# A change to a kernel

A Trainium2 kernel in raw Bass. Each change is traced through the code before it is run; then its result is given, and at the end why.

## The inputs

From the reference program:

~~~python
kernel_name = 'mk_perceiver_d1_seqx_r2_ac9f15'
~~~

The reference program's inputs, by name, type and shape:

~~~text
x: float32 [1, 256, 2048]
ctx_4096: float32 [1, 25088, 2048]
L0_attn_Wq: float32 [2048, 64, 32]
L0_attn_bq: float32 [64, 32]
L0_attn_Wk: float32 [2048, 64, 8]
L0_attn_bk: float32 [64, 8]
L0_attn_Wv: float32 [2048, 64, 8]
L0_attn_bv: float32 [64, 8]
L0_ffn_W_base: float32 [2048, 2048]
L0_ffn_b_base: float32 [2048]
L0_ffn_W_gate: float32 [8, 2048]
L0_ffn_A: float32 [8, 16, 2048]
L0_ffn_B: float32 [8, 2048, 16]
~~~

## The kernel

This version passes the check below. Parts that the changes do not touch are left out, as marked.

~~~python
from contextlib import ExitStack
import concourse.bass as bass
from concourse import mybir
F32 = mybir.dt.float32
U32 = mybir.dt.uint32
ALU = mybir.AluOpType
ACT = mybir.ActivationFunctionType
AX = mybir.AxisListType
F32R = mybir.dt.float32r
BF16 = mybir.dt.bfloat16
P = 128
BANK = 512
LN_EPS = 1e-5
# ... lines 14 to 19 stand in the diff
OUT_BANK = 6
def perceiver_block(nc, x, ctx, wq, bq, wk, bk, wv, bv, w_base, b_base, w_gate, lora_a, lora_b, out):
    _, TOK, DIM = x.shape
    KEYS = ctx.shape[1]
    DH, HEADS = bq.shape
    KVH = bk.shape[1]
    REP = HEADS // KVH
    EXPERTS, RANK, _ = lora_a.shape
    OUTF = w_base.shape[0]
    TT = TOK // P
    DC = DIM // P
    KB = 512
    KT = KB // P
    NB = KEYS // KB
    PIECES = 4
# ... lines 35 to 38 left out
    FB = OUTF // KB
    OCT = P // 8
    SQ = 32
    QR = P // SQ
    QF = DIM // QR
    RG = KB // SQ
    HALF = QF // 2
    CH = DC // 2
    RING_CH = 4
    RING_TR = 4
    LEAD = 3
    AHEAD = 3
    assert TT == 2 and QKC == BANK and ER == P and NB * KB == KEYS and NB % 2 == 1 and DIM == PIECES * BANK
    X_GROUPS = TT * DC // 4
    G_X0 = 0
    G_PT = G_X0 + X_GROUPS
    G_X1 = G_PT + TT * NB
    G_A = G_X1 + X_GROUPS
# ... lines 57 to 60 left out
    X_START = (G_X0, G_X1)
# ... lines 62 to 66 left out
    PC = QKC // P
# ... lines 68 to 81 left out
    with ExitStack() as stack:
        def sem(name):
            return stack.enter_context(nc.semaphore(name))
# ... lines 85 to 90 left out
        def put(at, name, shape, dt=F32):
            return nc.alloc_sbuf_tensor_at(name, shape, dt, offset=at)
        def sb(name, shape, dt=F32):
            size = 4
            for n in shape[1:]:
                size *= n
            return put(room(size), name, shape, dt)
        KIB = 1024
        at_raw = room(16 * KIB)
        at_quart = room(32 * KIB)
        at_hi = room(32 * KIB)
        at_lo = room(32 * KIB)
        at_chunk = room(16 * KIB)
# ... lines 104 to 109 stand in the diff
        tr = put(at_tr, "tr", [P, RING_TR, KB])
        ch_hi = put(at_chunk, "ch_hi", [P, RING_CH, KB], F32R)
        ch_lo = put(at_chunk + 8 * KIB, "ch_lo", [P, RING_CH, KB], F32R)
        probs = put(at_probs, "probs", [P, TT, KB])
        pt_hi = put(at_probs + 4 * KIB, "pt_hi", [P, TT, KT, P], F32R)
        pt_lo = put(at_probs + 8 * KIB, "pt_lo", [P, TT, KT, P], F32R)
        wq_in = put(at_probs + 12 * KIB, "wq_in", [P, DIM])
        wq_out = put(at_probs + 20 * KIB, "wq_out", [P, QKC])
        win = put(at_probs + 12 * KIB, "win", [P, P // SQ, DIM // QR])
        stage = put(at_probs + 20 * KIB, "stage", [P, 4 * P])
        stage2 = put(at_probs + 12 * KIB, "stage2", [P, 4 * P])
        stages = (stage, sb("stage_b", [P, 4 * P]))
        at_b = room(8 * KIB)
        b_nat = put(at_b, "b_nat", [P, DC, ER])
        x1_sum = put(at_b, "x1_sum", [P, TT, QKC])
        scrap = put(at_b + 4 * KIB, "scrap", [P, TT, QKC])
        at_acc = room(16 * KIB)
        acc = put(at_acc, "acc", [P, TT, DIM])
        more_hi = put(at_acc, "more_hi", [P, RING_CH, KB], F32R)
        more_lo = put(at_acc + 8 * KIB, "more_lo", [P, RING_CH, KB], F32R)
        xt_hi = sb("xt_hi", [P, DC, TOK], F32R)
# ... lines 131 to 136 stand in the diff
        x_nat = put(at_quart, "x_nat", [P, TT, DIM])
        side_rows = put(at_quart + 16 * KIB, "side_rows", [P, DIM])
        w_rows = (put(at_quart + 24 * KIB, "w_rows0", [P, KT, BANK]), put(at_probs + 12 * KIB, "w_rows1", [P, KT, BANK]),
                  put(at_raw, "w_rows2", [P, KT, BANK]), put(at_raw + 8 * KIB, "w_rows3", [P, KT, BANK]))
        a_nat = put(at_quart + 24 * KIB, "a_nat", [P, DIM])
        k_nat = put(at_probs, "k_nat", [P, TT, 3, QKC], BF16)
        q_nat = put(at_quart, "q_nat", [P, TT, 3, QKC], BF16)
        qk_rest = put(at_quart + 6 * KIB, "qk_rest", [P, TT, QKC])
# ... lines 145 to 155 left out
        v_dup = put(at_lo, "v_dup", [P, TT, KVH, 2, DH])
        att_t = put(at_lo, "att_t", [P, 4, 4, P])
        scrap2 = put(at_lo, "scrap2", [P, TT, QKC])
        o_norm = put(at_lo + 8 * KIB, "o_norm", [P, KVH, P])
        b_t = put(at_lo + 12 * KIB, "b_t", [P, OUTF])
        b_base_all = put(at_lo + 20 * KIB, "b_base_all", [P, OUTF])
# ... lines 162 to 169 left out
        neg_max = sb("neg_max", [P, 2, TT])
        blk_max = sb("blk_max", [P, TT])
        alpha = sb("alpha", [P, 2, TT])
        row_sum = sb("row_sum", [P, TT])
        denom = sb("denom", [P, TT])
        denom_s = sb("denom_s", [P, TT])
        stats = sb("stats", [P, TT, 4, 6])
        mean_var = sb("mean_var", [P, TT, 2])
        var_eps = sb("var_eps", [P, TT])
        std = sb("std", [P, TT])
        ln_a = sb("ln_a", [P, TT])
        ln_b = sb("ln_b", [P, TT])
        late_at = [at_lo + 28 * KIB]
        late_end = at_lo + 32 * KIB
        def late(name, shape, dt=F32):
# ... lines 185 to 191 left out
        att_max = late("att_max", [P, 2, 8])
        att_rs = late("att_rs", [P, 2, 32])
        gate_m = late("gate_m", [P, TT])
        gate_e = late("gate_e", [P, TT, EXPERTS])
        gate_s = late("gate_s", [P, TT])
        gate_r = late("gate_r", [P, TT])
        gate_p = late("gate_p", [P, TT, EXPERTS])
        top8 = late("top8", [P, TT, 8])
        top_i = late("top_i", [P, TT, 8], U32)
        top_f = late("top_f", [P, TT, 2])
        top_s = late("top_s", [P, TT])
        top_w = late("top_w", [P, TT, 2])
        pick = late("pick", [P, TT, 2, EXPERTS])
        route = late("route", [P, TT, EXPERTS])
        hw = late("hw", [P, TT, ER])
        hw_t = late("hw_t", [P, TT, P])
        late_at = [at_probs + KIB * 4]
        late_end = at_probs + KIB * 8
        o_sum = late("o_sum", [P, TT, 2])
        o_mean = late("o_mean", [P, TT])
        mean4 = late("mean4", [P, TT])
        cross = late("cross", [P, TT])
        square = late("square", [P, TT])
        shift = late("shift", [P, TT])
        var3 = late("var3", [P, TT])
        lg = late("lg", [P, TT, EXPERTS])
        ln3_a = late("ln3_a", [P, TT])
        ln3_b = late("ln3_b", [P, TT])
        warm = late("warm", [P, 4])
        ps = stack.enter_context(nc.psum_tensor("ps", [P, 8, BANK], F32))
        qk_dram = nc.dram_tensor("qk_dram", (2, 3, KVH, TOK, DH), BF16)
        wq_dram = nc.dram_tensor("wq_dram", (DIM, QKC), F32)
        wt_dram = nc.dram_tensor("wt_dram", (DC, P, OUTF), F32)
        wp_dram = nc.dram_tensor("wp_dram", (PC, P, OUTF), F32)
# ... lines 226 to 231 stand in the diff
        wq_loaded = sem("wq_loaded")
        wq_half = sem("wq_half")
        wq_summed = sem("wq_summed")
        wq_stored = sem("wq_stored")
        group_done = sem("group_done")
        hi_drained = sem("hi_drained")
        lo_drained = sem("lo_drained")
        plain_done = sem("plain_done")
        plain_drained = sem("plain_drained")
        nat_hi_ready = sem("nat_hi_ready")
        nat_ready = [sem(f"nat_ready{j}") for j in range(PIECES)]
        chunk_transposed = sem("chunk_transposed")
# ... lines 244 to 249 left out
        xhat_ready = sem("xhat_ready")
# ... lines 251 to 257 left out
        out_ready = sem("out_ready")
# ... lines 259 to 308 left out
        wk_rows = wk.rearrange("(a c i) d h -> a i c (d h)", a=QR, i=SQ)
        wv_rows = wv.rearrange("(a c i) d h -> a i c (d h)", a=QR, i=SQ)
        wq_rows = wq_dram.rearrange("(a c i) n -> a i c n", a=QR, i=SQ)
# ... lines 312 to 315 left out
        class Turn:
            def __init__(self, i, step, off=0):
                self.i, self.step, self.off, self.parity = i, step, off, (1 + step) % 2
                self.first = isinstance(i, int) and i < 0
                self.last = isinstance(i, int) and 2 * i + 1 + step == NB - 1
                self.over = isinstance(i, int) and 2 * i + 1 + step == NB
                self.second = isinstance(i, int) and 2 * i + 1 + step == 1
            def times(self, n, plus=0):
# ... lines 324 to 329 stand in the diff
            return SCORE_BANK + v - PIECES if by_tiles and v >= PIECES else OUT_BANK + v % 2
        FIRST = Turn(-1, 1)
        START = (Turn(0, 0), Turn(0, 1))
        PAIRS = (NB - 3) // 2
        WQ_PAIRS = DC // 2
        LAST_M = PAIRS - WQ_PAIRS
        assert LAST_M == OUTF // P - 1
        REST = (Turn(PAIRS, 0), Turn(PAIRS, 1))
# ... lines 338 to 343 left out
        def in_w_pairs(eng, work):
            with eng.Fori(0, PAIRS - WQ_PAIRS) as m:
                for step in range(2):
                    work(Turn(m, step, WQ_PAIRS), m)
        block = stack.enter_context(nc.Block())
        @block.sync
        def _(sp):
            def load_rows(j, src):
# ... lines 352 to 360 stand in the diff
            def load_in_chunks(to, src, a, done):
                sp.dma_start(to.rearrange("p (c a i) -> p a c i", a=QR, i=SQ)[:, a],
                             src[:, a * QF:(a + 1) * QF].rearrange("p (c i) -> p c i", i=SQ)).then_inc(done, 16)
            def load_win(m):
                for a in range(QR):
                    sp.dma_start(win[a * SQ:(a + 1) * SQ],
                                 w_base[bass.ds(m * P, P), a * QF:(a + 1) * QF].rearrange("(r j) x -> j r x", j=SQ)
                                 ).then_inc(win_loaded, 16)
            def store_turned(m, k):
                sp.wait_ge(win_turned, m * 5 + k + 1)
                if k < 4:
                    to, of = wt_dram[4 * k:4 * k + 4, :, bass.ds(m * P, P)], stages[k % 2]
                else:
                    to, of = wp_dram[:, :, bass.ds(m * P, P)], stage2
                sp.dma_start(to.rearrange("c p o -> p c o"), of[:].rearrange("p (c o) -> p c o", c=4)).then_inc(wt_stored[k], 16)
            for t in range(TT):
                for half in range(2):
# ... lines 378 to 386 stand in the diff
            def next_block(turn, m=None):
                step = turn.step if m is not None else None
                quarter = ctx_quarter
# ... lines 390 to 403 stand in the diff
                    sp.wait_ge(nat_ready[j], turn.times(1, 1))
                    load_rows(j + 2, ctx_rows(turn.times(KB), j + 2))
                    if j == 0 and step == 1:
                        store_turned(m, 4)
                if step == 0:
                    store_turned(m, 2)
                if step == 1:
# ... lines 411 to 422 stand in the diff
            sp.wait_ge(wq_stored, 16 * DC)
            load_win(0)
            in_w_pairs(sp, next_block)
            def load_expert(e):
                sp.dma_start(b_nat[:, :, e * RANK:(e + 1) * RANK],
                             lora_b[e].rearrange("(o p) r -> p o r", p=P)).then_inc(b_loaded, 16)
            next_block(REST[0], LAST_M)
            for e in range(EXPERTS // 2):
                load_expert(e)
            def load_w_rows(j, src):
                for a in range(QR):
                    sp.dma_start(w_rows[j][a * SQ:(a + 1) * SQ], src[a][:, 4 * j:4 * j + 4, :]).then_inc(w_rows_loaded[j], 16)
            last_row0 = REST[1].times(KB)
            sp.wait_ge(chunk_transposed, DC * (NB - 1) + CH)
            store_turned(LAST_M, 3)
            for j in range(2):
                sp.wait_ge(nat_ready[j + 2], NB - 1)
                load_rows(j, ctx_rows(last_row0, j))
# ... lines 441 to 443 left out
            sp.wait_ge(chunk_transposed, DC * NB)
# ... lines 445 to 448 left out
            sp.wait_ge(nat_ready[0], NB)
            load_rows(2, ctx_rows(last_row0, 2))
            store_turned(LAST_M, 4)
            sp.wait_ge(nat_ready[1], NB)
            load_rows(3, ctx_rows(last_row0, 3))
# ... lines 454 to 456 left out
            for j in range(2, PIECES):
                sp.wait_ge(nat_ready[j], NB)
# ... lines 459 to 461 left out
            for a in range(QR):
                load_in_chunks(side_rows[64:64 + EXPERTS, :], w_gate, a, gate_loaded)
            for n, rows in ((1, wq_rows), (2, wv_rows)):
                for j in range(PIECES):
                    sp.wait_ge(nat_ready[j], NB + n)
                    load_w_rows(j, rows)
# ... lines 468 to 472 left out
            def heads_back(w, to, parts):
                sp.wait_ge(qk_stored, TT * (2 - w) * 16)
                for k, part in enumerate(parts):
                    for t in range(TT):
                        at = P // TT * t + KVH * k
                        sp.dma_start(to[at:at + KVH], qk_dram[w, part, :, t * P:(t + 1) * P]).then_inc(qk_back, 16)
            store_qk(0, 1, k_nat)
            sp.wait_ge(nat_ready[0], NB + 3)
            for a in range(QR):
                load_in_chunks(a_nat[:], lora_a.rearrange("e r d -> (e r) d"), a, a_loaded)
            sp.wait_ge(nat_ready[1], NB + 3)
            heads_back(1, k_t, K_PARTS)
            store_qk(1, 0, q_nat)
            for j in range(2, PIECES):
                sp.wait_ge(nat_ready[j], NB + 3)
# ... lines 488 to 490 left out
            for i in range(FB * TT):
                ob, t = i // TT, i % TT
                sp.wait_ge(y_ready, i + 1)
                sp.dma_start(out_dram[:, t, ob * KB:(ob + 1) * KB], x2_b[:, t, ob * KB:(ob + 1) * KB]).then_inc(stored, 16)
            sp.wait_ge(stored, 16 * FB * TT)
        @block.gpsimd
        def _(pool):
            pool.memset(ident[:, :], 0.0).then_inc(consts_set, 1)
            pool.memset(ones[:, :], 1.0).then_inc(consts_set, 1)
            pool.iota(iota8[:, :], [[1, EXPERTS]], base=0, channel_multiplier=0,
                      allow_small_or_imprecise_dtypes=True).then_inc(consts_set, 1)
# ... lines 502 to 504 left out
            pool.wait_ge(consts_set, 3)
            pool.affine_select(out=ident[:, :], in_=ident[:, :], compare_op=ALU.not_equal, fill=1.0,
                               base=0, pattern=[[-1, P]], channel_multiplier=1).then_inc(consts, 1)
            for t in range(TT):
                pool.memset(acc[:, t, :], 0.0).then_inc(acc_updated, 1)
            def lo_piece(j, ready):
                pool.wait_ge(nat_hi_ready, ready)
                for t in range(KT):
                    last = pool.tensor_tensor(nat_lo[:, j, t], raw[:, j % 2, t], nat_hi[:, j, t].bitcast(F32), ALU.subtract)
                last.then_inc(nat_ready[j], 1)
            def split_block(turn, pieces=range(PIECES)):
# ... lines 516 to 521 stand in the diff
                    pool.dma_start(wq_in[:], wq[bass.ds(i * (2 * P) + step * P, P)].rearrange("p d h -> p (d h)")
                                   ).then_inc(wq_loaded, 16)
                    split_block(Turn(i, step), range(2))
                    pool.wait_ge(wq_loaded, i * 32 + 16 * step + 16)
                    pool.tensor_tensor(w4[:, :, 0], w4[:, :, 0], w4[:, :, 1], ALU.add).then_inc(wq_half, 1)
                    pool.tensor_tensor(w4[:, :, 2], w4[:, :, 2], w4[:, :, 3], ALU.add).then_inc(wq_half, 1)
                    pool.wait_ge(wq_half, i * 4 + 2 * step + 2)
                    pool.tensor_tensor(wq_out[:], w4[:, :, 0], w4[:, :, 2], ALU.add).then_inc(wq_summed, 1)
# ... lines 530 to 548 left out
            for j in range(PIECES - 1):
# ... lines 550 to 552 left out
                last.then_inc(nat_ready[j], 1)
            def load_base(w):
                if w < BASE_W:
                    of = wt_dram[w % DC, :, w // DC * KB:(w // DC + 1) * KB]
                else:
                    of = wp_dram[w % PC, :, (w - BASE_W) // PC * KB:((w - BASE_W) // PC + 1) * KB]
# ... lines 559 to 571 left out
            pool.wait_ge(xhat_ready, 2 * TT)
            pool.wait_ge(lo_drained, G_A)
            def sums(src, out, rows, before):
                quads = src[rows].rearrange("p (n j) -> p n j", j=REP)
                first, second = half_sum[0][rows], half_sum[1][rows]
                pool.tensor_tensor(first, quads[:, :, 0], quads[:, :, 1], ALU.add).then_inc(a_summed, 1)
                pool.tensor_tensor(second, quads[:, :, 2], quads[:, :, 3], ALU.add).then_inc(a_summed, 1)
                pool.wait_ge(a_summed, before + 2)
                for c in range(PC):
                    cols = slice(c * P, (c + 1) * P)
                    to = out[rows, cols].rearrange("p (a b g) -> p b a g", a=QR, b=PC)
                    pool.tensor_tensor(to, first[:, cols].rearrange("p (b a g) -> p b a g", a=QR, b=PC),
                                       second[:, cols].rearrange("p (b a g) -> p b a g", a=QR, b=PC),
                                       ALU.add).then_inc(a_summed, 1)
                pool.wait_ge(a_summed, before + 2 + PC)
            pool.wait_ge(gate_loaded, 16 * QR)
            sums(side_rows, gate_sum, slice(64, 64 + EXPERTS), 0)
            pool.wait_ge(a_loaded, 16 * QR)
# ... lines 590 to 599 left out
            def add_bias(piece):
                t, cols = piece // FB, slice(piece % FB * KB, (piece % FB + 1) * KB)
# ... lines 602 to 612 left out
        def _(act):
            def bank4(bank):
                return ps[:, bank, :].rearrange("p (a m) -> p a m", a=4)
            def hi_group(g, bank, dst, src):
                act.wait_ge(group_done, g + 1)
                act.copy(dst, src).then_inc(hi_drained, 1)
            def plain_group(h, dst):
                act.wait_ge(plain_done, h + 1)
                act.copy(dst, bank4(PLAIN_BANK + h % 2)).then_inc(plain_drained, 1)
            def hi_x_tile(g0, tile):
                for k in range(tile * X_GROUPS // TT, (tile + 1) * X_GROUPS // TT):
                    hi_group(g0 + k, k % X_RING, xt_hi[:, (k % 4) * 4:(k % 4) * 4 + 4, (k // 4) * P:(k // 4 + 1) * P],
                             bank4(k % X_RING))
            def hi_chunk(number, c):
                act.wait_ge(chunk_transposed, number + 1)
                if not isinstance(number, int) or number >= RING_CH:
                    act.wait_ge(chunk_used, number + 1 - RING_CH)
# ... lines 630 to 633 left out
            def hi_piece(j, loads, free, users):
                act.wait_ge(raw_loaded[j], loads)
                if users is not None:
                    act.wait_ge(users, free)
                act.copy(nat_hi[:, j], raw[:, j % 2]).then_inc(nat_hi_ready, 1)
            def softmax(turn, q):
                new, old = 1 - turn.parity, turn.parity
                act.wait_ge(max_ready, turn.times(TT, q + 1))
                act.activation(probs[:, q, :], ps[:, SCORE_BANK + TT * new + q, :], ACT.Exp,
                               bias=neg_max[:, new, q:q + 1],
                               accum_out=row_sum[:, q:q + 1]).then_inc(probs_ready, 1)
                act.activation(alpha[:, new, q:q + 1], neg_max[:, old, q:q + 1], ACT.Exp,
                               bias=neg_max[:, new, q:q + 1], scale=-1.0).then_inc(alpha_ready, 1)
            def probs_group(turn, q):
                hi_group(turn.times(TT, G_PT + q - TT), q, pt_hi[:, q], bank4(q))
# ... lines 649 to 677 stand in the diff
            for turn in START:
                iteration(turn)
            in_pairs(act, iteration)
            in_w_pairs(act, lambda turn, m: iteration(turn))
            for turn in REST:
                iteration(turn)
            end = Turn(NB // 2, 0)
            for q in range(TT):
                softmax(end, q)
            late_row_piece(end, 2)
            for q in range(TT):
                probs_group(end, q)
            late_row_piece(end, 3)
# ... lines 691 to 694 left out
            def wk_piece(j):
                w_piece(0, j, out_ready, 8 * (NB - 1) + PIECES + j + 1)
# ... lines 697 to 704 left out
            hi_x_tile(G_X1, 0)
# ... lines 706 to 708 left out
            hi_x_tile(G_X1, 1)
            def first_parts(n, to):
                for t in range(TT):
                    act.wait_ge(qkv_done, n * TT + t + 1)
                    act.copy(to[:, t, 0].rearrange("p (g d) -> p g d", g=KVH),
                             ps[:, QKV_BANKS[n] + t, :].rearrange("p (d g) -> p g d", g=KVH)).then_inc(qk_part1, 1)
            def second_parts(n, to):
                for t in range(TT):
                    act.wait_ge(qk_rested, n * TT + t + 1)
                    act.copy(to[:, t, 1], qk_rest[:, t]).then_inc(qk_part2, 1)
# ... lines 719 to 725 left out
            def keep_base(ob):
# ... lines 727 to 730 left out
                act.activation(base_x[:, 0, ob * KB:(ob + 1) * KB], ps[:, 0, :], ACT.Copy,
# ... lines 732 to 745 left out
            src = ps[:, QKV_BANKS[2], :].rearrange("p (d g) -> p g d", g=KVH)
            act.copy(v_dup[:, 0, :, 0, :], src).then_inc(v_copied[0], 1)
            act.copy(v_dup[:, 0, :, 1, :], src).then_inc(v_copied[0], 1)
            def v_group(k):
                t, half = k // 2, k % 2
                act.wait_ge(plain_done, H_V + k + 1)
                for j in range(2):
                    rows, col = slice(DH * j, DH * (j + 1)), (KVH + 1) * j + 4 * half
                    tokens = bank4(PLAIN_BANK + k % 2)[rows].rearrange("p g (m j) -> p g m j", j=2)[:, :, :, j]
                    last = act.copy(v_t[rows, t, :, col:col + 4].rearrange("p m g -> p g m"), tokens)
                    if j == 1:
                        last.then_inc(plain_drained, 1)
            def exponent(o):
                act.wait_ge(att_shifted, o + 1)
                act.activation(att_e[:, o % 2, :], att_e[:, o % 2, :], ACT.Exp, scale=SCALE).then_inc(att_exped, 1)
            for w in range(RING_CH, PRE_W + RING_CH):
                hi_base(w)
                k = w - RING_CH
                if k in A_AFTER:
                    for g in A_AFTER[k]:
                        hi_group(G_A + g, G_A + g, ag_hi[:, 4 * g:4 * g + 4, 0:ER], bank4(MID_BANK + (G_A + g) % 2))
                if k == GATE_AFTER:
                    hi_group(G_GATE, G_GATE, ag_hi[:, :, ER:AG],
                             ps[:, MID_BANK + G_GATE % 2, 0:DC * EXPERTS].rearrange("p (c n) -> p c n", c=DC))
                if k == SUM_AFTER:
                    act.wait_ge(nat_ready[1], NB + 3)
                    hi_group(G_SUM, G_SUM, sum_hi[:, :, 0:ER], bank4(MID_BANK + G_SUM % 2))
                if k == GSUM_AFTER:
                    hi_group(G_GSUM, G_GSUM, sum_hi[:, :, ER:AG],
# ... lines 775 to 803 left out
            act.activation(warm[:, 0:1], ones[:, 0:1], ACT.Sqrt)
# ... lines 805 to 812 left out
            for t in range(TT):
                hi_group(G_OC + t, G_OC + t, oc_hi[:, :, t * P:(t + 1) * P], bank4(PLAIN_BANK + t))
# ... lines 815 to 819 left out
            act.activation(warm[:, 1:2], ones[:, 0:1], ACT.Exp)
            for w in range(MORE_W + RING_CH, MORE_W + RING_CH + EXP_AT):
                hi_base(w)
            for t in range(TT):
                act.wait_ge(gate_max, 1)
                act.activation(gate_e[:, t, :], lg[:, t, :], ACT.Exp, bias=gate_m[:, t:t + 1],
# ... lines 826 to 831 left out
        def _(dve):
# ... lines 833 to 838 left out
            def bank4(bank):
                return ps[:, bank, :].rearrange("p (a m) -> p a m", a=4)
            def lo_group(g, dst, src, hi):
                dve.wait_ge(hi_drained, g + 1)
                dve.tensor_tensor(dst, src, hi.bitcast(F32), ALU.subtract).then_inc(lo_drained, 1)
            def lo_x_tile(g0, tile):
                for k in range(tile * X_GROUPS // TT, (tile + 1) * X_GROUPS // TT):
                    c, t = slice((k % 4) * 4, (k % 4) * 4 + 4), slice((k // 4) * P, (k // 4 + 1) * P)
                    lo_group(g0 + k, xt_lo[:, c, t], bank4(k % X_RING), xt_hi[:, c, t])
# ... lines 848 to 857 left out
            def normalise(t, src, dst):
                to = dst[:, t, :].rearrange("p (c a i) -> p a c i", a=QR, i=SQ)
                from_ = src[:, t, :].rearrange("p (a c i) -> p a c i", a=QR, i=SQ)
                dve.tensor_scalar(to, from_, mean_var[:, t, 0:1], ln_a[:, t:t + 1],
                                  ALU.subtract, ALU.mult).then_inc(xhat_ready, 1)
            for t in range(TT):
                for i in range(4):
                    if i % 2 == 0:
                        dve.wait_ge(x_loaded[t][i // 2], 16)
                    last = dve.bn_stats(stats[:, t, i, :], x_in[:, t, i * 512:(i + 1) * 512])
                link(last)
                variance(t)
# ... lines 870 to 893 stand in the diff
                    dve.wait_ge(max_ready, turn.times(TT))
                    dve.wait_ge(scores_ready, turn.times(1))
                else:
                    dve.wait_ge(chunk_used, turn.times(DC))
                dve.tensor_reduce(blk_max[:, q:q + 1], ps[:, SCORE_BANK + TT * new + q, :], AX.X, ALU.max,
                                  negate=True).then_inc(blkmax_ready, 1)
                dve.wait_ge(blkmax_ready, turn.times(TT, q + 1 - TT))
                dve.tensor_tensor(neg_max[:, new, q:q + 1], neg_max[:, old, q:q + 1],
                                  blk_max[:, q:q + 1], ALU.min).then_inc(max_ready, 1)
            def rescale(turn):
                dve.wait_ge(acc_updated, turn.times(8, 2 - 8))
                dve.wait_ge(denom_ready, turn.times(1))
                dve.wait_ge(alpha_ready, turn.times(TT))
                dve.tensor_tensor(denom_s[:, :], denom[:, :], alpha[:, 1 - turn.parity, :], ALU.mult).then_inc(denom_scaled, 1)
                dve.wait_ge(denom_scaled, turn.times(1))
                dve.tensor_tensor(denom[:, :], denom_s[:, :], row_sum[:, :], ALU.add).then_inc(denom_ready, 1)
            def add_pieces(turn, vs):
                for v in vs:
                    dc, q = piece_of(v, turn.over)
                    piece = acc[:, q, dc * BANK:(dc + 1) * BANK]
                    dve.wait_ge(out_ready, turn.times(8, v + 1 - 8))
# ... lines 915 to 917 left out
            def add_late_piece(turn, v):
                dc, q = piece_of(v, False)
                piece = acc[:, q, dc * BANK:(dc + 1) * BANK]
                dve.wait_ge(out_ready, turn.times(8, v + 1 - 16))
                dve.scalar_tensor_tensor(piece, piece, alpha[:, turn.parity, q:q + 1], ps[:, out_bank(v, False), :],
                                         ALU.mult, ALU.add).then_inc(acc_updated, 1)
            def probs_group(turn, q):
                lo_group(turn.times(TT, G_PT + q - TT), pt_lo[:, q], bank4(q), pt_hi[:, q])
            ADD_AFTER = {9: 0, 11: 1, 13: 2, 15: 3, 17: 4}
            ADD_LATE_AFTER = {3: 5, 5: 6, 7: 7}
            def turn_win(m, k):
# ... lines 929 to 935 left out
                if k < 4:
                    src, dst = win[:].rearrange("p r (c i) -> p c r i", i=SQ)[:, 4 * k:4 * k + 4], stages[k % 2]
                else:
                    src, dst = stage[:].rearrange("p (r c i) -> p c r i", r=4, i=SQ), stage2
                dve.transpose(dst[:].rearrange("p (c r j) -> p c r j", c=4, j=SQ), src).then_inc(win_turned, 1)
            def iteration(turn, m=None):
                lagging = not turn.first and not turn.second
                if not turn.first:
                    for q in range(TT):
                        maximum(turn, q)
                for c in range(LEAD, DC if turn.last else DC + LEAD):
# ... lines 947 to 953 stand in the diff
                        add_late_piece(turn, ADD_LATE_AFTER[c])
                    if c == 7 and not turn.first:
                        probs_group(turn, 1)
                        rescale(turn)
                    if c in ADD_AFTER and not turn.first:
                        add_pieces(turn, (ADD_AFTER[c],))
                    if m is not None and (turn.step, c) in TURN_AFTER:
                        turn_win(m, TURN_AFTER[turn.step, c])
            iteration(FIRST)
# ... lines 963 to 996 left out
            lo_x_tile(G_X1, 0)
# ... lines 998 to 1000 left out
            def lo_w_piece(n, j):
                dve.wait_ge(nat_hi_ready, (NB + n) * PIECES + j + 1)
                dve.tensor_tensor(nat_lo[:, j], w_rows[j][:], nat_hi[:, j].bitcast(F32), ALU.subtract).then_inc(nat_ready[j], 1)
# ... lines 1004 to 1006 left out
            lo_x_tile(G_X1, 1)
# ... lines 1008 to 1024 left out
            def keep_base(ob):
# ... lines 1026 to 1029 left out
                dve.tensor_scalar(base_x[:, 1, ob * KB:(ob + 1) * KB], ps[:, 1, :], ln_b[:, 1:2], None,
# ... lines 1031 to 1044 left out
            src = ps[:, QKV_BANKS[2] + 1, :].rearrange("p (d g) -> p g d", g=KVH)
            dve.tensor_copy(v_dup[:, 1, :, 0, :], src).then_inc(v_copied[1], 1)
            dve.tensor_copy(v_dup[:, 1, :, 1, :], src).then_inc(v_copied[1], 1)
# ... lines 1048 to 1057 left out
            for w in range(RING_CH, PRE_W + RING_CH):
# ... lines 1059 to 1061 left out
                if k in A_AFTER:
                    for g in A_AFTER[k]:
                        lo_group(G_A + g, ag_lo[:, 4 * g:4 * g + 4, 0:ER], bank4(MID_BANK + (G_A + g) % 2),
                                 ag_hi[:, 4 * g:4 * g + 4, 0:ER])
                if k == GATE_AFTER:
                    lo_group(G_GATE, ag_lo[:, :, ER:AG],
                             ps[:, MID_BANK + G_GATE % 2, 0:DC * EXPERTS].rearrange("p (c n) -> p c n", c=DC), ag_hi[:, :, ER:AG])
                if k == SUM_AFTER:
                    lo_group(G_SUM, sum_lo[:, :, 0:ER], bank4(MID_BANK + G_SUM % 2), sum_hi[:, :, 0:ER])
                if k == GSUM_AFTER:
                    lo_group(G_GSUM, sum_lo[:, :, ER:AG],
# ... lines 1073 to 1110 left out
            for t in range(TT):
# ... lines 1112 to 1114 left out
                dve.tensor_scalar(oc_nat[:, t, :].rearrange("p (c a x) -> p a c x", c=PC, a=QR),
                                  o_nat[:, t, :].rearrange("p (a c x) -> p a c x", c=PC, a=QR),
                                  o_mean[:, t:t + 1], None, ALU.subtract).then_inc(oc_ready, 1)
            def lo_oc(t):
                lo_group(G_OC + t, oc_lo[:, :, t * P:(t + 1) * P], bank4(PLAIN_BANK + t), oc_hi[:, :, t * P:(t + 1) * P])
# ... lines 1120 to 1183 left out
            def with_base(ob):
                for t in range(TT):
                    piece = slice(ob * KB, (ob + 1) * KB)
                    link(dve.scalar_tensor_tensor(x2_b[:, t, piece], base_x[:, t, piece], ln3_a[:, t:t + 1], x2_b[:, t, piece],
                                                  ALU.mult, ALU.add))
            def result(ob):
                for t in range(TT):
                    piece = slice(ob * KB, (ob + 1) * KB)
# ... lines 1192 to 1205 left out
        def _(pe):
# ... lines 1207 to 1211 left out
            def group(g, bank, ins, back=RING):
                if not isinstance(g, int) or g >= back:
                    pe.wait_ge(lo_drained, g + 1 - back)
                for a, src in enumerate(ins):
                    last = pe.transpose(ps[:, bank, a * P:(a + 1) * P], src, ident[:, :])
                last.then_inc(group_done, 1)
            def x_groups(n, g0, src, tiles=range(TT)):
                for k in [k for k in range(X_GROUPS) if k // 4 in tiles]:
                    if k % 4 == 0:
                        pe.wait_ge(xhat_ready, TT * n + k // 4 + 1)
                    if k == 2 and n == 1:
                        pe.wait_ge(acc_updated, 8 * (NB - 1) + 2 + PIECES + 2)
                    group(g0 + k, k % X_RING, back=k + 1 if k < X_RING else X_RING, ins=
                          [src[:, k // 4, ((k % 4) * 4 + a) * P:((k % 4) * 4 + a + 1) * P] for a in range(4)])
            def x_part(part, c, t):
                return part[:, c, t * P:(t + 1) * P]
            def plain_group(h, ins):
                if h >= 2:
                    pe.wait_ge(plain_drained, h - 1)
                for a, src in enumerate(ins):
# ... lines 1232 to 1240 stand in the diff
                                   ch_hi[:, c % RING_CH, :], ch_lo[:, c % RING_CH, :], start=(c == 0), stop=(c == DC - 1))
                    if q == 0 and c == DC - 1:
                        last.then_inc(scores_ready, 1)
                last.then_inc(chunk_used, 1)
            def probs_group(turn, q):
                pe.wait_ge(probs_ready, turn.times(TT, q + 1 - TT))
                group(turn.times(TT, G_PT + q - TT), q, [probs[:, q, a * P:(a + 1) * P] for a in range(4)])
            def weighted_piece(turn, v):
                if v == 0:
                    pe.wait_ge(lo_drained, turn.times(TT, G_PT))
                dc, q = piece_of(v, turn.over)
                pe.wait_ge(nat_ready[dc], turn.times(1))
                if not (turn.over and v >= PIECES):
                    pe.wait_ge(acc_updated, turn.times(8, v + 1 - 8))
# ... lines 1255 to 1257 left out
                last.then_inc(out_ready, 1)
            def late_piece(turn, v):
                dc, q = piece_of(v, False)
                pe.wait_ge(nat_ready[dc], turn.times(1, -1))
                pe.wait_ge(acc_updated, turn.times(8, v + 1 - 16))
# ... lines 1263 to 1265 left out
                last.then_inc(out_ready, 1)
            def iteration(turn):
                lagging = not turn.first and not turn.second
                for c in range(DC):
                    chunk_scores(turn, c)
                    if c in LATE_AFTER and lagging:
                        late_piece(turn, LATE_AFTER[c])
                    if c in (2, 3) and not turn.first:
                        probs_group(turn, c - 2)
                    if c in PIECE_AFTER and not turn.first:
                        weighted_piece(turn, PIECE_AFTER[c])
            iteration(FIRST)
# ... lines 1278 to 1290 left out
            x_groups(1, G_X1, x_nat, tiles=(0,))
            weighted_piece(end, TT * PIECES - 1)
            bias = (side_rows[0:1, 0:QKC], side_rows[32:32 + REP, 0:QKC], side_rows[0:1, QKC:2 * QKC])
            bias_ones = (ones[0:1, :], ones[32:32 + REP, :], ones[0:1, :])
            def projection(n, c, t):
                last = product(QKV_BANKS[n] + t, x_part(xt_hi, c, t), x_part(xt_lo, c, t),
# ... lines 1297 to 1306 left out
            for t in range(TT):
                projection_bias(0, t)
                pe.wait_ge(lo_drained, G_X1 + X_GROUPS // TT * (t + 1))
                for c in range(DC):
                    if c % 4 == 0:
                        pe.wait_ge(nat_ready[c // 4], NB + 1)
                    projection(0, c, t)
                    if t == 0 and c == 11:
                        x_groups(1, G_X1, x_nat, tiles=(1,))
            for n in (1, 2):
# ... lines 1317 to 1322 left out
                for c in range(DC):
                    if c % 4 == 0:
                        pe.wait_ge(nat_ready[c // 4], NB + n + 1)
# ... lines 1326 to 1332 left out
            def base_chunk(w):
                ob, c = w // DC, w % DC
                split_done(w)
                for t in range(TT):
                    if c == 0 and ob:
                        pe.wait_ge(base_kept[t], ob)
                    last = product(t, x_part(xt_hi, c, t), x_part(xt_lo, c, t),
# ... lines 1340 to 1351 left out
            def chunk_cols(src, c):
                return src[:, c * P:(c + 1) * P]
            def gate_group(g, src, count):
                pe.wait_ge(lo_drained, g - 1)
                for c in range(count):
                    last = pe.transpose(ps[:, MID_BANK + g % 2, c * EXPERTS:(c + 1) * EXPERTS],
                                        chunk_cols(src[64:64 + EXPERTS], c),
                                        ident[64:64 + EXPERTS, 64:64 + EXPERTS])
                last.then_inc(group_done, 1)
            for w in range(PRE_W):
                base_chunk(w)
                if w in A_AFTER:
                    if 0 in A_AFTER[w]:
                        pe.wait_ge(a_loaded, 16 * QR)
                        pe.wait_ge(qk_rested, 2 * TT)
                    for g in A_AFTER[w]:
                        group(G_A + g, MID_BANK + (G_A + g) % 2, [chunk_cols(a_nat, 4 * g + a) for a in range(4)])
                if w == GATE_AFTER:
                    pe.wait_ge(gate_loaded, 16 * QR)
                    gate_group(G_GATE, side_rows, DC)
                if w == SUM_AFTER:
                    pe.wait_ge(a_summed, 2 * (2 + PC))
                    group(G_SUM, MID_BANK + G_SUM % 2, [chunk_cols(a_sum, a) for a in range(PC)])
# ... lines 1375 to 1383 left out
                if w == PRE_W - 2:
                    pe.wait_ge(qk_back, 16 * TT * (len(Q_PARTS) + len(K_PARTS)))
                    pe.wait_ge(lo_drained, G_GSUM + 1)
# ... lines 1387 to 1399 left out
            def router_chunks(first, end_):
                for c in range(first, end_):
                    for t in range(TT):
                        if c == 0:
                            pe.wait_ge(base_kept[t], FB)
                        last = product(t, x_part(xt_hi, c, t), x_part(xt_lo, c, t), ag_hi[:, c, :], ag_lo[:, c, :],
# ... lines 1406 to 1438 left out
            for t in range(TT):
                pe.wait_ge(oc_ready, t + 1)
                group(G_OC + t, PLAIN_BANK + t, [chunk_cols(oc_nat[:, t], c) for c in range(PC)], back=t + 1)
            router_chunks(14, DC)
            for t in range(TT):
                pe.wait_ge(lo_drained, G_OC + t + 1)
# ... lines 1445 to 1458 left out
            def experts_out(ob):
                for t in range(TT):
                    pe.matmul(ps[:, SUM_BANKS[ob] + t, :], hw_t[:, t, :], b_t[:, ob * KB:(ob + 1) * KB],
# ... lines 1462 to 1478 left out
QKV_BANKS = (6, 4, 6)
# ... lines 1480 to 1505 left out
~~~

## The check

Each version is built for the chip and then run in the instruction-level simulator with its race detector on. The run must end, and the outputs must be finite and agree with the reference within bounds. A version can fail by a data race, a semaphore race, a deadlock, NaN or inf, wrong values, a read of memory that it has not written, or a refusal by the build. The simulator fills memory that was never written with NaN and refuses most reads of bytes that still belong to an earlier tile. The race detector takes semaphore waits and drains, with what follows from them, as order. Queue order serves between TensorE's matmuls and transposes, except in the row-tile case below; on another engine it does not order a compute instruction's write after an earlier compute instruction's read, whatever the distance. It also counts as data races, when nothing orders them, two engines on one PSUM bank and 32-partition quadrant, reads included; two matmuls from different row tiles of one tiling mode into one bank and quadrant; and two Pool instructions in which different Q7 cores both read or both write the same 16 partitions, the cores being counted from each operand's start partition. A wait on an engine's compute instruction covers its earlier compute instructions. Most reads of SBUF or PSUM bytes last written under another tensor's name are refused, padding included.

## Change 1, to the kernel above

~~~diff
--- before.py
+++ after.py
@@ -14,6 +14,7 @@
 LOWEST = -3.0e38
 RING = 2
 X_RING = 4
+X0_BANKS = (0, 1, 6, 7)
 PLAIN_BANK = 2
 SCORE_BANK = 2
 MID_BANK = 4
@@ -104,6 +105,7 @@
         at_probs = room(22 * KIB)
         raw = put(at_raw, "raw", [P, 2, KT, BANK])
         quart = put(at_quart, "quart", [P, 2, RG, HALF])
+        quart0 = put(at_lo, "quart0", [P, 2, RG, HALF])
         nat_hi = put(at_hi, "nat_hi", [P, PIECES, KT, BANK], F32R)
         nat_lo = put(at_lo, "nat_lo", [P, PIECES, KT, BANK], F32R)
         at_tr = room(8 * KIB)
@@ -131,6 +133,7 @@
         xt_lo = sb("xt_lo", [P, DC, TOK], F32R)
         ident = sb("ident", [P, P])
         ones = sb("ones", [P, P])
+        early_exp = sb("early_exp", [P, 1])
         iota8 = sb("iota8", [P, EXPERTS])
         x_in = put(at_hi, "x_in", [P, TT, DIM])
         x_hat0 = put(at_hi + 16 * KIB, "x_hat0", [P, TT, DIM])
@@ -226,6 +229,7 @@
         x_loaded = [[sem(f"x_loaded{t}_{half}") for half in range(2)] for t in range(TT)]
         raw_loaded = [sem(f"raw_loaded{j}") for j in range(PIECES)]
         quart_loaded = [sem(f"quart_loaded{h}") for h in range(2)]
+        quart0_loaded = [sem(f"quart0_loaded{h}") for h in range(2)]
         bias_loaded = sem("bias_loaded")
         consts = sem("consts")
         consts_set = sem("consts_set")
@@ -324,6 +328,8 @@
                 if isinstance(self.i, int):
                     return n * (2 * self.i + 1 + self.step) + plus
                 return self.i * (2 * n) + n * (2 * self.off + 1 + self.step) + plus
+        def x0_part(part, k):
+            return part[:, k // TT * 4:k // TT * 4 + 4, k % TT * P:(k % TT + 1) * P]
         def piece_of(v, by_tiles):
             return (v % PIECES, v // PIECES) if by_tiles else (v // TT, v % TT)
         def out_bank(v, by_tiles):
@@ -352,9 +358,9 @@
                 sp.dma_start(raw[:, j % 2], src).then_inc(raw_loaded[j], 16)
             def ctx_rows(row0, j):
                 return ctx[0, bass.ds(row0, KB), j * BANK:(j + 1) * BANK].rearrange("(t p) d -> p t d", p=P)
-            def load_quarters(h, src):
+            def load_quarters(h, src, to=quart, done=quart_loaded):
                 for a in range(QR):
-                    sp.dma_start(quart[a * SQ:(a + 1) * SQ, h], src(a)).then_inc(quart_loaded[h], 16)
+                    sp.dma_start(to[a * SQ:(a + 1) * SQ, h], src(a)).then_inc(done[h], 16)
             def ctx_quarter(row0, h):
                 return lambda a: ctx[0, bass.ds(row0, KB), a * QF + h * HALF:a * QF + (h + 1) * HALF].rearrange(
                     "(r j) x -> j r x", j=SQ)
@@ -378,9 +384,14 @@
                     cols = slice(half * DIM // 2, (half + 1) * DIM // 2)
                     sp.dma_start(x_in[:, t, cols], x_dram[:, t, cols]).then_inc(x_loaded[t][half], 16)
             for h in range(2):
-                load_quarters(h, ctx_quarter(0, h))
+                load_quarters(h, ctx_quarter(0, h), quart0, quart0_loaded)
+            load_quarters(0, ctx_quarter(KB, 0))
             for j in range(2):
                 load_rows(j, ctx_rows(0, j))
+            load_quarters(1, ctx_quarter(KB, 1))
+            for j in range(2):
+                sp.wait_ge(nat_ready[j], 1)
+                load_rows(j + 2, ctx_rows(0, j + 2))
             def next_quarters(turn, h, src):
                 sp.wait_ge(chunk_transposed, turn.times(DC, CH * (h + 1)))
                 load_quarters(h, src)
@@ -390,14 +401,12 @@
                 next_quarters(turn, 0, quarter(turn.times(KB, KB), 0))
                 if step == 1:
                     store_turned(m, 3)
-                if not turn.first and not turn.second:
-                    for j in range(2):
-                        sp.wait_ge(nat_ready[j + 2], turn.times(1))
-                        load_rows(j, ctx_rows(turn.times(KB), j))
+                for j in range(2):
+                    sp.wait_ge(nat_ready[j + 2], turn.times(1))
+                    load_rows(j, ctx_rows(turn.times(KB), j))
                 if step == 0:
                     store_turned(m, 0)
-                if not turn.first:
-                    next_quarters(turn, 1, quarter(turn.times(KB, KB), 1))
+                next_quarters(turn, 1, quarter(turn.times(KB, KB), 1))
                 if step == 0:
                     store_turned(m, 1)
                 for j in range(2):
@@ -411,12 +420,6 @@
                     for k in (3, 4):
                         sp.wait_ge(wt_stored[k], m * 16 + 16)
                     load_win(m + 1)
-                if turn.first:
-                    next_quarters(turn, 1, quarter(turn.times(KB, KB), 1))
-                    for j in range(2):
-                        sp.wait_ge(nat_ready[j + 2], turn.times(1, 1))
-                        load_rows(j, ctx_rows(turn.times(KB, KB), j))
-            next_block(FIRST)
             for turn in START:
                 next_block(turn)
             in_pairs(sp, next_block)
@@ -516,6 +519,7 @@
                 for j in pieces:
                     lo_piece(j, turn.times(PIECES, j + 1))
             w4 = wq_in[:].rearrange("p (n j) -> p n j", j=REP)
+            pool.wait_ge(chunk_transposed, DC)
             split_block(FIRST)
             with pool.Fori(0, WQ_PAIRS) as i:
                 for step in range(2):
@@ -649,29 +653,29 @@
             def row_piece(turn, j):
                 hi_piece(j, turn.times(16, 16), turn.times(8, 2 * j + 2 - 8), None if turn.first else out_ready)
             def late_row_piece(turn, j):
-                hi_piece(j, turn.times(16), turn.times(8, 2 * j + 2 - 16), out_ready)
-            FIRST_ROWS = {4: 0, 6: 1, 13: 2, 16: 3}
+                hi_piece(j, turn.times(16), turn.times(8, 2 * j + 2 - 16), None if turn.second else out_ready)
+            FIRST_ROWS = {16: 0, 18: 1}
+            SECOND_ROWS = {15: 0, 18: 1}
             ROWS = {11: 0, 15: 1}
             def iteration(turn):
-                lagging = not turn.first and not turn.second
+                late = {} if turn.first else {8: 2, 11: 3} if turn.second else {LEAD: 2, 7: 3}
                 for c in range(LEAD, DC if turn.last else DC + LEAD):
                     hi_chunk(turn.times(DC, c), c)
                     if c == LEAD and not turn.first:
                         for q in range(TT):
                             softmax(turn, q)
-                        if lagging:
-                            late_row_piece(turn, 2)
                     if c in (6, 7) and not turn.first:
                         probs_group(turn, c - 6)
-                    if c == 7 and lagging:
-                        late_row_piece(turn, 3)
-                    rows = FIRST_ROWS if turn.first else ROWS
+                    if c in late:
+                        late_row_piece(turn, late[c])
+                    rows = FIRST_ROWS if turn.first else SECOND_ROWS if turn.second else ROWS
                     if c in rows:
                         row_piece(turn, rows[c])
             for t in range(TT):
                 deviation(0, t)
-            for t in range(TT):
-                hi_x_tile(G_X0, t)
+            act.activation(early_exp[:, 0:1], ones[:, 0:1], ACT.Exp)
+            for k in range(X_GROUPS):
+                hi_group(G_X0 + k, X0_BANKS[k % X_RING], x0_part(xt_hi, k), bank4(X0_BANKS[k % X_RING]))
             for c in range(LEAD):
                 hi_chunk(c, c)
             iteration(FIRST)
@@ -870,24 +874,31 @@
             factors(0, slice(0, TT), 1, ln_a, ln_b)
             for t in range(TT):
                 normalise(t, x_in, x_hat0)
-            for t in range(TT):
-                lo_x_tile(G_X0, t)
+            def lo_x0(k):
+                lo_group(G_X0 + k, x0_part(xt_lo, k), bank4(X0_BANKS[k % X_RING]), x0_part(xt_hi, k))
+            for k in range(X_GROUPS - LEAD):
+                lo_x0(k)
             def transpose_chunk(number, c, blocks):
                 if not isinstance(number, int) or number >= RING_TR:
                     dve.wait_ge(chunk_split, number + 1 - RING_TR)
+                zeroth = isinstance(number, int) and number < DC
                 if c % CH == 0:
-                    dve.wait_ge(quart_loaded[c // CH % 2], blocks)
-                src = quart[:, c // CH % 2].rearrange("p r (c i) -> p c r i", i=SQ)[:, c % CH]
+                    if zeroth:
+                        dve.wait_ge(quart0_loaded[c // CH % 2], 16 * QR)
+                    else:
+                        dve.wait_ge(quart_loaded[c // CH % 2], blocks)
+                src = (quart0 if zeroth else quart)[:, c // CH % 2].rearrange("p r (c i) -> p c r i", i=SQ)[:, c % CH]
                 dve.transpose(tr[:, c % RING_TR, :].rearrange("p (r i) -> p r i", i=SQ), src).then_inc(chunk_transposed, 1)
             def lo_chunk(number, c):
                 dve.wait_ge(chunk_hi, number + 1)
                 dve.tensor_tensor(ch_lo[:, c % RING_CH, :], tr[:, c % RING_TR, :], ch_hi[:, c % RING_CH, :].bitcast(F32),
                                   ALU.subtract).then_inc(chunk_split, 1)
             for c in range(AHEAD):
-                transpose_chunk(c, c, 16 * QR)
+                transpose_chunk(c, c, 0)
             for c in range(LEAD):
                 lo_chunk(c, c)
-                transpose_chunk(c + AHEAD, c + AHEAD, 16 * QR)
+                transpose_chunk(c + AHEAD, c + AHEAD, 0)
+                lo_x0(X_GROUPS - LEAD + c)
             def maximum(turn, q):
                 new, old = 1 - turn.parity, turn.parity
                 if q == 0:
@@ -947,7 +958,7 @@
                     lo_chunk(turn.times(DC, c), c)
                     n = c + AHEAD
                     if n < DC or not turn.last:
-                        transpose_chunk(turn.times(DC, n), n, turn.times(16 * QR, 16 * QR * (2 if n >= DC else 1)))
+                        transpose_chunk(turn.times(DC, n), n, turn.times(16 * QR, 16 * QR * (n // DC)))
                     if c == 6 and not turn.first:
                         probs_group(turn, 0)
                     if c in ADD_LATE_AFTER and lagging:
@@ -1232,9 +1243,15 @@
                     last = pe.transpose(ps[:, PLAIN_BANK + h % 2, a * P:(a + 1) * P], src, ident[:, :])
                 last.then_inc(plain_done, 1)
             pe.wait_ge(consts, 1)
-            x_groups(0, G_X0, x_hat0)
-            pe.wait_ge(lo_drained, G_X0 + X_GROUPS)
+            for k in range(X_GROUPS):
+                if k < TT:
+                    pe.wait_ge(xhat_ready, k + 1)
+                group(G_X0 + k, X0_BANKS[k % X_RING],
+                      [x_hat0[:, k % TT, (k // TT * 4 + a) * P:(k // TT * 4 + a + 1) * P] for a in range(4)],
+                      back=X_RING)
             def chunk_scores(turn, c):
+                if turn.first and c % 4 == 0:
+                    pe.wait_ge(lo_drained, G_X0 + TT * (c // 4 + 1))
                 pe.wait_ge(chunk_split, turn.times(DC, c + 1))
                 for q in range(TT):
                     last = product(SCORE_BANK + TT * turn.parity + q, x_part(xt_hi, c, q), x_part(xt_lo, c, q),
~~~

### Trace

1. The diff, hunk by hunk.
- `X0_BANKS = (0, 1, 6, 7)` names PSUM banks for the first x transposes.
- `quart0` is a new tensor at `at_lo`, under `nat_lo`.
- `early_exp` is a new [P, 1] tensor.
- `quart0_loaded` adds two semaphores.
- `x0_part` gives a new group order: chunks k // 2 * 4 onward, tile k % 2.
- `load_quarters` takes a destination and a semaphore list.
- SP prologue: block 0 goes to `quart0`, block 1 to `quart`, and rows j + 2 wait on `nat_ready[j]`.
- `next_block` loses its FIRST branches, and the FIRST call goes.
- Pool gains `pool.wait_ge(chunk_transposed, DC)`.
- ACT: `FIRST_ROWS`, `SECOND_ROWS` and `late` schedules, an Exp of `ones` into `early_exp`, x groups in the new banks.
- DVE: `lo_x0`, `zeroth`, and `blocks` lowered by one block.
- PE: x groups interleaved over tiles; `chunk_scores` waits in stages on `lo_drained`.

2. Does `quart0` fit, and who else uses its bytes? RG = 16 and HALF = 256, so 2*16*256*4 = 32 KiB, exactly `at_lo`. Pool's `nat_lo` writes start after `chunk_transposed` reaches 16, and the sixteenth transpose is the last read of `quart0`. A wait on a DVE instruction covers its earlier ones, so that reuse is ordered by the new Pool wait. Printed tensors such as `v_dup` and `b_t` there belong to later phases. Whether `deviation` touches `scrap2` is not printed.

3. Do the quarter counts agree? FIRST has multiplier 0. Chunks 0 to 15 use `quart0_loaded` at 64, which is four DMAs of 16. In FIRST, n = 16 waits `quart_loaded[0]` at 0 + 64*1 = 64, filled by the prologue load of block 1. START[0] has multiplier 1: n = 8 waits 64 on half 1, and n = 16 waits 128. The 128 comes from `next_quarters(turn, 0, ...)`, which first waits for `chunk_transposed` 16 + 8 = 24, the last read of block 1's half 0. A later turn with multiplier b waits 64*b, then 64*(b + 1). The counts are consistent.

4. Row pieces. In FIRST, ACT takes pieces 0 and 1 at c = 16 and 18 with `raw_loaded` 16. Pool then raises `nat_ready[0]` and `[1]` to 1, and SP reloads both `raw` slots as pieces 2 and 3. START[0] takes them at c = 8 and 11 with `turn.times(16)` = 16. SP next waits `nat_ready[2]` at 1 and loads block 1 piece 0, bringing `raw_loaded[0]` to 32; ACT waits 16 + 16 = 32 at c = 15. The `nat_hi_ready` order 1, 2, 3, 4, 5 matches Pool's `times(PIECES, j + 1)`. START[1] takes its late pieces at c = 3 and 7 with 32, loaded after `nat_ready[j]` reaches 2.

5. Can this order deadlock? Pool waits for pieces 2 and 3 from ACT in START[0]; ACT needs SP's reload, which needs only Pool's pieces 0 and 1. ACT's c = 15 wait is `out_ready` at 8 + 2 - 8 = 2. DVE already takes piece 1 at c = 11, so PE must issue v = 1 by then; `PIECE_AFTER` itself is not printed. No cycle shows.

6. May pieces 2 and 3 overwrite `nat_hi` without a user wait in START[0]? Those bytes are `at_hi` + 16 KiB, the old `x_hat0`. ACT has waited `group_done` for all eight groups, after PE's reads. Pieces 0 and 1 lie over `x_in`, whose last printed DVE read, `normalise`, precedes the transposes ACT waits for. Both overwrites are ordered.

7. PSUM. PE group k uses bank k % 4 of (0, 1, 6, 7), and `back=X_RING` waits for `lo_drained` k - 3, so the same bank's group k - 4 is drained. FIRST scores have parity 0 and use banks 2 and 3, disjoint from the x banks. START[0] uses banks 4 and 5. Probs group 8 in bank 0 waits `lo_drained` 7, past k = 4. Output banks 6 and 7 wait for at least G_PT + 2.

8. Does the interleave on DVE stall? ACT runs eight `hi_group` calls before `hi_chunk(0)`. PE's group 7 needs `lo_drained` 4, and DVE issues `lo_x0` for k = 0 to 4 before its first `lo_chunk`. That gives 5, so ACT proceeds. Then k = 5, 6, 7 follow. PE's `chunk_scores` at c = 0, 4, 8, 12 waits 2, 4, 6, 8, matching two tile groups per four chunks.

9. New read: `act.activation(early_exp[:, 0:1], ones[:, 0:1], ACT.Exp)`. The writer of `ones` is Pool: `pool.memset(ones[:, :], 1.0).then_inc(consts_set, 1)`. What orders ACT after it? Pool waits `consts_set` at 3 and raises `consts`; the printed waiter on `consts` is PE, in `pe.wait_ge(consts, 1)`. ACT inherits that through `group_done`, but its first `group_done` wait is in the `hi_group` loop, one line below the Exp. Before the Exp ACT runs only `deviation(0, t)`.

10. Could `deviation` carry the order? Its body is not printed. Its natural input is DVE's `variance(t)`, which follows `bn_stats`; the printed waits there are `x_loaded`, raised by SP's DMAs, which wait for nothing. DVE's opening lines 833 to 838 are left out. On the printed lines no chain leads from Pool's memset to ACT's Exp. The x loads take microseconds (the Trainium skill puts about 2 µs of fixed cost on a DMA), so the value is most likely 1.0 by then, yet time is not order: the skill states that engines synchronise only through semaphores. The later `warm` reads of `ones` come after `group_done` waits and are covered.

11. Is `early_exp` otherwise sound? It is an SBUF fp32 output of a ScalarE activation, legal, printed with no reader. It cannot affect values.

12. Weighing. Buffers, counts, banks and wait cycles close. The one open access is ACT's read of `ones` against Pool's memset, unordered on every schedule by the printed lines, and met early. Values would probably be right, so the expected failure is a reported data race; a hidden wait on the constants in `deviation` or in DVE's opening would turn it into a pass.

Verdict before the run: it fails with a data race (chance of passing: 13 in 100).

### Result

The version failed with a data race.

~~~text
RaceCondition: Single-core race (core 0)
READ(ones_75) without proper synchronization with prior op WRITE(ones_75) which is Pool instruction #6, but this READ is only synchronized with Pool instructions through #4.
Prior Instruction I-772 :  PL Memset out=[dt.float32@ones_75_set:[[128, 128], [1, 128]]] mode=Const constant=1065353216  update:S[consts_set]++1
Current Instruction I-1303 : ACT Activation out=[dt.float32@early_exp_76_set:[[1, 128], [1, 1]]] in=[dt.float32@ones_75_set:[[128, 128], [1, 1]], 0, 1, 0] func=ActivationFunctionType.Exp 
~~~

## Trying a fix

Step 9 found this fault: ACT I-1303, the `early_exp` Exp, reads `ones_75` while ordered only through Pool #4, and memset I-772 is Pool #6. ACT needs its own wait on `consts`, placed directly before the Exp, so the early position stays; the `warm` reads follow it.

~~~diff
--- before.py
+++ after.py
@@ -674,4 +674,5 @@
             for t in range(TT):
                 deviation(0, t)
+            act.wait_ge(consts, 1)
             act.activation(early_exp[:, 0:1], ones[:, 0:1], ACT.Exp)
             for k in range(X_GROUPS):
~~~

Pool raises `consts` from `affine_select`, after its wait for `consts_set` at 3, so the new wait covers the memset of `ones`. PE already needs the same count, and nothing printed before it on Pool depends on ACT, so no cycle appears. No space or count changes. The remaining risk is a second race that this one hid, likely around `quart0` over `at_lo` if an omitted line uses `scrap2` early; the printed lines show none. Chance of passing: 87 in 100.

The patched version passed the check.

The run confirms that a wait on `consts` before the Exp removes the reported race and that no second race stood behind it; the patched version was not run on a chip. The patch cures the fault and keeps all of the change. It holds ACT for `affine_select` too, which the Exp does not need, a little more order than the memset requires. Moving the Exp below the first `hi_group` would also serve, at the cost of its early position.

## Why change 1 failed

The deciding rule comes from the check and a skill page: engines synchronise only through semaphores, and between ACT and Pool the race detector takes only semaphore waits and drains, with what follows from them, as order. Before the change the printed reads of `ones` on ACT were the `warm` ones, which come after `group_done` waits and so inherit PE's wait on the constants.

On a chip the read would be unordered too. A wrong value would reach only `early_exp`, a name this change introduces and nothing reads, so the code shows no harm to an output. Not run on a chip.

The trace in hindsight. The forecast was right. Step 9 decided it: it found that ACT's "first `group_done` wait is in the `hi_group` loop, one line below the Exp". Step 10 left open whether the unprinted `deviation` body or DVE's unprinted opening carries the order; the result settles that neither does. The pass of the patched version, which adds only a wait, also bears out in the simulator what steps 2 to 8 closed: the `quart0` reuse, the 64 and 128 quarter counts, the row-piece waits and the bank order. Step 5 rested on the unprinted `PIECE_AFTER`, and step 2 left `scrap2` open; the pass reports no fault at either.

To carry over. When a change adds an early instruction that reads a shared constant, find what orders that engine after the constant's writer ahead of the read; a wait on another engine helps only if a chain of waits or a barrier leads from it to the reading engine before the new line.
